# A change to a kernel

A Trainium2 kernel in raw Bass. Each change is traced through the code before it is run; then its result is given, and at the end why.

## The inputs

From the reference program:

~~~python
kernel_name = 'mk_xattn_ffn_d4_seqx_r8_860b36'
~~~

The reference program's inputs, by name, type and shape:

~~~text
x: float32 [16, 64, 256]
ctx_2048: float32 [16, 64, 256]
mask_BxSxS2_ff0: float32 [16, 64, 64]
L0_ffn_w1: float32 [1024, 256]
L0_ffn_w2: float32 [256, 1024]
L1_ffn_gate_w: float32 [256, 8]
L1_ffn_w_gate: float32 [8, 256, 176]
L1_ffn_w_up: float32 [8, 256, 176]
L1_ffn_w_down: float32 [8, 176, 256]
L1_ffn_sw_gate: float32 [256, 352]
L1_ffn_sw_up: float32 [256, 352]
L1_ffn_sw_down: float32 [352, 256]
L2_xattn_gamma: float32 []
L2_ffn_router_w: float32 [256, 32]
L2_ffn_router_bias: float32 [32]
L2_ffn_w_gate: float32 [32, 256, 128]
L2_ffn_w_up: float32 [32, 256, 128]
L2_ffn_w_down: float32 [32, 128, 256]
L2_ffn_sw_gate: float32 [256, 256]
L2_ffn_sw_up: float32 [256, 256]
L2_ffn_sw_down: float32 [256, 256]
L3_xattn_wq: float32 [256, 256]
L3_xattn_bq: float32 [256]
L3_xattn_wk: float32 [256, 256]
L3_xattn_bk: float32 [256]
L3_xattn_wv: float32 [256, 256]
L3_xattn_bv: float32 [256]
L3_xattn_wo: float32 [256, 256]
L3_xattn_bo: float32 [256]
L3_ffn_gate_w: float32 [16, 256]
L3_ffn_sgate_w: float32 [1, 256]
L3_ffn_w13: float32 [16, 352, 256]
L3_ffn_w2: float32 [16, 256, 176]
L3_ffn_shared_gate_up_w: float32 [1408, 256]
L3_ffn_shared_down_w: float32 [256, 704]
~~~

## The kernel

This version passes the check below. Parts that the changes do not touch are left out, as marked.

~~~python
import numpy as np
from contextlib import ExitStack
import concourse.bass as bass
from concourse import mybir
F32 = mybir.dt.float32
F32R = mybir.dt.float32r
BF16 = mybir.dt.bfloat16
ALU = mybir.AluOpType
ACT = mybir.ActivationFunctionType
AX = mybir.AxisListType
P = 128
B, S, D = 16, 64, 256
T = B * S
NI = T // P
NK = D // P
# ... lines 16 to 21 left out
        self.eng, self.sem, self.count = eng, sem, 0
# ... lines 23 to 29 left out
    def sb(self, name, shape, dt=F32):
        return self.ctx.enter_context(self.nc.sbuf_tensor(f"{self.name}_{name}", shape, dt))
# ... lines 32 to 39 left out
    def sem(self, name):
        handle = self.nc.alloc_semaphore(f"{self.name}_{name}")
        Stage.held.append(handle)
        return handle
# ... lines 44 to 66 left out
def bc(ap, *dims):
    return bass.AP(ap.tensor, ap.offset, [list(ap.ap[0])] + [list(d) for d in dims])
class Norm:
    def __init__(self, st, x, xn, groups=((0, NI),), with_shift=False):
# ... lines 71 to 124 left out
    def apply(self, i):
        self.nc.vector.tensor_scalar(self.xn[:, i, :], self.x[:, i, :], self.mv[:, i, 0:1], self.root[:, i:i + 1],
                                     ALU.subtract, ALU.mult).then_inc(self.xn_ready, 1)
# ... lines 128 to 139 left out
class Parts:
    def __init__(self, st, tag, src, late, part=None):
        self.nc, self.src, self.late = st.nc, src, late
        self.part = st.sb(f"{tag}_part", [P, 3, NI, D], BF16) if part is None else part
# ... lines 144 to 149 left out
    def ready(self, eng, part, g):
        eng.wait_ge(*self.pick((self.hi_ready, self.mid_ready, self.lo_ready)[part], g))
    def high(self, g):
        t = slice(*CUTS[g])
        self.nc.scalar.activation(self.part[:, 0, t, :], self.src[:, t, :],
                                  ACT.Copy).then_inc(self.pick(self.hi_ready, g)[0], 1)
    def mid(self, act, g):
        t = slice(*CUTS[g])
        act.wait_ge(*self.pick(self.rest_ready, g))
        self.nc.scalar.activation(self.part[:, 1, t, :], self.src[:, t, :],
                                  ACT.Copy).then_inc(self.pick(self.mid_ready, g)[0], 1)
    def take_high(self, eng, tt, g):
        t = slice(*CUTS[g])
        eng.wait_ge(*self.pick(self.hi_ready, g))
        tt(self.src[:, t, :], self.src[:, t, :], self.part[:, 0, t, :],
           ALU.subtract).then_inc(self.pick(self.rest_ready, g)[0], 1)
    def take_mid(self, eng, tt, g):
        t = slice(*CUTS[g])
        eng.wait_ge(*self.pick(self.mid_ready, g))
        tt(self.part[:, 2, t, :], self.src[:, t, :], self.part[:, 1, t, :],
           ALU.subtract).then_inc(self.pick(self.lo_ready, g)[0], 1)
    def all_on_vector(self, dve, g):
        t, v = slice(*CUTS[g]), self.nc.vector
        v.tensor_copy(self.part[:, 0, t, :], self.src[:, t, :]).then_inc(self.hi_ready[1], 1)
        self.take_high(dve, v.tensor_tensor, g)
        dve.wait_ge(*self.pick(self.rest_ready, g))
        v.tensor_copy(self.part[:, 1, t, :], self.src[:, t, :]).then_inc(self.mid_ready[1], 1)
# ... lines 177 to 229 left out
class UnitKeys:
# ... lines 231 to 278 left out
    def high(self, act, g):
        act.wait_ge(self.scaled, g + 1)
        self.nc.scalar.activation(self.m.unit_part[:, 0, self.pair(g), :], self.keys[:, self.pair(g), :],
                                  ACT.Copy).then_inc(self.hi_ready, 1)
    def take_high(self, pool, g):
        src = self.keys[:, self.pair(g), :]
        pool.wait_ge(self.hi_ready, g + 1)
        self.nc.gpsimd.tensor_tensor(src, src, self.m.unit_part[:, 0, self.pair(g), :],
                                     ALU.subtract).then_inc(self.rest_ready, 1)
    def mid(self, act, g):
        act.wait_ge(self.rest_ready, g + 1)
        self.nc.scalar.activation(self.m.unit_part[:, 1, self.pair(g), :], self.keys[:, self.pair(g), :],
                                  ACT.Copy).then_inc(self.mid_ready, 1)
    def take_mid(self, pool, g):
        pool.wait_ge(self.mid_ready, g + 1)
        self.nc.gpsimd.tensor_tensor(self.m.unit_part[:, 2, self.pair(g), :], self.keys[:, self.pair(g), :],
                                     self.m.unit_part[:, 1, self.pair(g), :], ALU.subtract).then_inc(self.lo_ready, 1)
def store_unit_keys(sp, m, stored):
    for c in range(CH):
        for part in range(3):
            dst = bass.AP(m.k_unit.tensor, m.k_unit.offset + (3 * c + part) * HEADS * D,
                          [[3 * CH * HEADS * D, B], [D, HEADS], [1, D]])
            sp.dma_start(dst, m.unit_part[:, part, c, :]).then_inc(stored, 16)
def place_last_attention(m):
    flat = m.v[:].rearrange("p b n -> p (b n)")
    def part(at, n):
# ... lines 305 to 308 left out
    m.w_largest, m.w_deq, m.w_factor = [part(4 * NK * D + NK * T + 4 * n, 2) for n in range(3)]
# ... lines 310 to 379 left out
        n, at = divmod(c, CHUNKS // 2)
# ... lines 381 to 396 left out
class Front:
# ... lines 398 to 413 left out
        at = m.unit_part_at
# ... lines 415 to 438 left out
    def split_high(self, eng, copy, t):
        eng.wait_ge(self.first_loaded[t], 16)
        copy(self.first_hi[t][:], self.first_raw[t][:]).then_inc(self.first_hi_ready, 1)
    def split_low(self, pool, t):
        pool.wait_ge(self.first_hi_ready, t + 1)
        self.nc.gpsimd.tensor_tensor(self.first_lo[t][:], self.first_raw[t][:], self.first_hi[t][:],
                                     ALU.subtract).then_inc(self.first_lo_ready, 1)
# ... lines 446 to 482 left out
    def copy(self, eng, copy, g, bank):
        lo, hi = self.groups[g]
        eng.wait_ge(self.turned, g + 1)
        copy(self.x_t[:, :, lo * P:hi * P],
             bank[:, 0:NK * (hi - lo) * P].rearrange("p (k n) -> p k n", k=NK)).then_inc(self.x_t_ready, 1)
    def part(self, tile, g):
        lo, hi = self.groups[g]
        c, at = lo // 4, lo % 4 * P
        return tile[:].rearrange("p (k c) n -> p k c n", c=2)[:, :, c, at:at + (hi - lo) * P]
    def high(self, eng, copy, g):
        lo, hi = self.groups[g]
        eng.wait_ge(self.x_t_ready, g + 1)
        copy(self.part(self.x_hi, g), self.x_t[:, :, lo * P:hi * P]).then_inc(self.x_hi_ready, 1)
    def low(self, dve, g):
        lo, hi = self.groups[g]
        dve.wait_ge(self.x_hi_ready, g + 1)
        self.nc.vector.tensor_tensor(self.part(self.x_lo, g), self.x_t[:, :, lo * P:hi * P], self.part(self.x_hi, g),
                                     ALU.subtract).then_inc(self.x_lo_ready, 1)
# ... lines 501 to 525 left out
def attention(nc, m, a, layer, front, o):
# ... lines 527 to 532 left out
    with ExitStack() as ctx:
        st = Stage(nc, ctx, f"a{layer}")
# ... lines 535 to 562 left out
        one = st.sb("one", [P, 1])
# ... lines 564 to 566 left out
            m.same = st.sb("same", [P, P])
# ... lines 568 to 600 left out
        with nc.Block() as block:
            @block.sync
            def _(sp):
                def store_q(g, b2):
# ... lines 605 to 607 left out
                    for i in range(lo, hi):
                        dst = bass.AP(m.q_parts.tensor, m.q_parts.offset + (i * 2 + b2) * 3 * CH * ROW,
                                      [[D, HEADS * CH], [CH * ROW, 3], [1, D]])
                        sp.dma_start(dst, parts.part[64 * b2:64 * b2 + 64, :, i, :]).then_inc(q_stored[g][b2], 16)
                def store_k(g):
# ... lines 613 to 615 left out
                    for i in range(lo, hi):
                        dst = bass.AP(m.k_plain.tensor, m.k_plain.offset + i * 6 * CH * ROW,
                                      [[D, P], [2 * CH * ROW, 3], [1, D]])
                        sp.dma_start(dst, key_parts.part[:, :, i, :]).then_inc(k_stored[g], 16)
# ... lines 620 to 660 left out
                if layer == 0:
# ... lines 662 to 664 left out
                    sp.dma_start(m.ident[:], a["ident"]).then_inc(ident_loaded, 16)
                    sp.dma_start(m.gamma[:, 0:1], bass.AP(a["gamma"].tensor, 0, [[0, P], [1, 1]])).then_inc(ident_loaded, 16)
# ... lines 667 to 770 left out
            def _(pe):
# ... lines 772 to 813 left out
                def weigh(b, quarter, turns):
                    odd, t = quarter // 2, quarter % 2
                    if t == 0:
                        pe.wait_ge(exp_done, PAIRS * b + 2 * (odd + 1))
                    if quarter == 0:
                        if b >= 1:
                            pe.wait_ge(out_copied, b)
                        if with_max and turns > 0:
                            pe.wait_ge(neg_copied, turns)
                        if layer == 0 and b == 0:
                            pe.wait_ge(m.v_spread, 2)
                            pe.wait_ge(m.v_ones, 4)
                    for j in range(4):
                        h = j + 4 * odd
                        at = (t * HEADS + h) * 32
                        last = nc.tensor.matmul(p_out[32 * j:32 * j + 32, 0:D],
                                                m.v[:, b, at:at + 32], probs[b % 2][:, h, t, :],
                                                start=(quarter == 0), stop=(quarter == 3))
                    if quarter == 3:
                        last.then_inc(weighed, 1)
# ... lines 834 to 905 left out
            def _(act):
                def spread_v(odd):
# ... lines 908 to 910 left out
                    nc.scalar.activation(v_columns(odd, 2 * odd, 1), src, ACT.Copy).then_inc(m.v_spread, 1)
                def copy_neg(b):
# ... lines 913 to 915 left out
                    nc.scalar.activation(neg_t[b % 3][:], p_out[0:3 * HEADS, D:2 * D], ACT.Copy).then_inc(neg_copied, 1)
# ... lines 917 to 927 left out
                def copy_out(b):
# ... lines 929 to 931 left out
                    nc.scalar.activation(out[b % OUTS][:], p_out[:, 0:D], ACT.Copy).then_inc(out_copied, 1)
# ... lines 933 to 1056 left out
            def _(dve):
                link = Link(dve, chain)
                tt = nc.vector.tensor_tensor
                def take_max(n):
# ... lines 1061 to 1064 left out
                    nc.vector.tensor_reduce(maxes[b % 3][:, :, h],
                                            p_max[:, n % 3, :].rearrange("p (t d) -> p t d", t=NK),
                                            axis=AX.X, op=ALU.max, negate=True).then_inc(max_taken, 1)
# ... lines 1068 to 1110 left out
                if with_max:
                    for n in range(B * HEADS):
                        if n == 6:
                            if layer == 0:
                                dve.wait_ge(ident_loaded, 32)
                                nc.vector.tensor_copy(m.ident_bf[:], m.ident[:]).then_inc(ident_ready, 1)
# ... lines 1117 to 1137 left out
                else:
                    copy = nc.vector.tensor_copy
# ... lines 1140 to 1175 left out
            def _(pool):
                tt = nc.gpsimd.tensor_tensor
                def split_max(b):
                    top, s = maxes[b % 3][:], neg[b % 2]
# ... lines 1180 to 1183 left out
                    tt(s[:, :, 0, :], top, one_b, ALU.mult).then_inc(neg_hi, 1)
                    pool.wait_ge(neg_hi, b + 1)
                    tt(rest[:], top, s[:, :, 0, :], ALU.subtract).then_inc(neg_rest, 1)
# ... lines 1187 to 1189 left out
                    tt(s[:, :, 2, :], rest[:], s[:, :, 1, :], ALU.subtract).then_inc(neg_split, 1)
# ... lines 1191 to 1289 left out
        self.experts, self.top, self.hidden = experts, top, hidden
# ... lines 1291 to 1297 left out
        at = (t - self.shared_tiles) * P
# ... lines 1299 to 1313 left out
def rank_top(nc, link, padded, eight, picked, n, top, between=lambda: None):
    for i in range(NI):
        last = nc.vector.max(eight[:, i, :], padded[:, i, :])
# ... lines 1317 to 1321 left out
        last = nc.vector.match_replace(picked[:, i, :], eight[:, i, :], padded[:, i, :], PAD)
    link(last)
def mixture(nc, m, a, layer, front, o):
# ... lines 1325 to 1329 left out
    with ExitStack() as ctx:
        st = Stage(nc, ctx, f"f{layer}")
# ... lines 1332 to 1339 left out
        shifted = st.sem("shifted")
# ... lines 1341 to 1455 left out
        with nc.Block() as block:
            @block.sync
            def _(sp):
# ... lines 1459 to 1474 left out
                if layer == 2:
                    src = a["router_bias"]
                    sp.dma_start(bias[:], bass.AP(src.tensor, src.offset, [[0, P], [1, E]])).then_inc(loaded, 16)
# ... lines 1478 to 1690 left out
            def _(act):
                def split_up(t, width=SUMS):
# ... lines 1693 to 1696 left out
                    nc.scalar.activation(up_hi[slot(t, 2)][:, 0:width], w_up[slot(t, 2)][:, 0:width],
                                         ACT.Copy).then_inc(up_hi_ready, 1)
                def split_down(t):
                    act.wait_ge(down_loaded[slot(t, 2)], uses(t, 2) * 16 + 16)
                    wait(act, down_done, t, 1, -1)
                    nc.scalar.activation(down_hi[slot(t, 2)][:], w_down[slot(t, 2)][:],
                                         ACT.Copy).then_inc(down_hi_ready, 1)
# ... lines 1704 to 1707 left out
                def early_high(t, c):
                    wait_weighed(act, t, c)
                    nc.scalar.activation(hid_parts(t, c)[0][:], weighed_of(t, c)[:],
                                         ACT.Copy).then_inc(hid_hi_done, 1)
# ... lines 1712 to 1720 left out
                def copy_m1(t):
                    wait(act, m1_done, t, 1, 1 - FIRST)
                    nc.scalar.activation(m1_copy, p_a[slot(t, 2)][:], ACT.Copy).then_inc(m1_copied, 1)
                def copy_m7(t):
                    wait(act, m7_done, t, 1, 1 - FIRST)
                    nc.scalar.activation(m7_copy, p_cc[:], ACT.Copy).then_inc(m7_copied, 1)
                def copy_u2(t):
                    wait(act, m6_done, t, 1, 1 - FIRST)
                    nc.scalar.activation(u2_copy, p_a[slot(t, 2)][:], ACT.Copy).then_inc(u2_copied, 1)
                def high(t, c):
                    wait(act, hid_done, t, 2, c + 1 - PLAIN)
                    src = p_a[slot(t, 2)] if c else p_b
                    nc.scalar.activation(hid_hi[slot(t, 2)][c][:], src[:], ACT.Copy).then_inc(hid_hi_done, 1)
# ... lines 1734 to 1755 left out
                def score():
# ... lines 1757 to 1759 left out
                    else:
                        act.wait_ge(shifted, 1)
# ... lines 1762 to 1765 left out
                if layer == 3:
# ... lines 1767 to 1779 left out
                    for c in range(2):
                        nc.scalar.activation(coef[0][:, c * 512:(c + 1) * 512], p_c[c][:],
                                             ACT.Copy).then_inc(coef_loaded[0], 16)
                    act.wait_ge(coef_loaded[0], 32)
                    nc.scalar.activation(coef[1][:], coef[0][:], ACT.Copy).then_inc(coef_loaded[1], 32)
# ... lines 1785 to 1807 left out
                for n, at in enumerate(SUM_ORDER):
                    act.wait_ge(x_sum_ready, n + 1)
                    nc.scalar.activation(s_hi[:, at, :], x_sum[:, at, :], ACT.Copy).then_inc(x_sum_hi_ready, 1)
# ... lines 1811 to 1823 left out
                for o in range(NK):
                    nc.scalar.activation(y_t[:, o, 0:512], p_y[o][0][:], ACT.Copy).then_inc(y_copied, 1)
                act.wait_ge(y_done, 2)
                nc.scalar.activation(y_t[:, 0, 512:1024], p_y[0][1][:], ACT.Copy).then_inc(y_copied, 1)
            @block.gpsimd
            def _(pool):
                def split_up(t, width=SUMS):
                    wait(pool, up_hi_ready, t, 1, -1)
                    nc.gpsimd.tensor_tensor(up_lo[slot(t, 2)][:, 0:width], w_up[slot(t, 2)][:, 0:width],
                                            up_hi[slot(t, 2)][:, 0:width], ALU.subtract).then_inc(up_lo_ready, 1)
                def split_down(t):
                    wait(pool, down_hi_ready, t, 1, 1)
                    nc.gpsimd.tensor_tensor(down_lo[slot(t, 2)][:], w_down[slot(t, 2)][:], down_hi[slot(t, 2)][:],
                                            ALU.subtract).then_inc(down_lo_ready, 1)
                def sum_weights(t):
                    tile_w = w_up[slot(t, 2)]
                    pool.wait_ge(up_loaded[slot(t, 2)], uses(t, 2) * 16)
                    nc.gpsimd.tensor_tensor(blocks(tile_w, S3, 2, 3), blocks(tile_w, A11, 1, 3),
                                            blocks(tile_w, A21, 1, 3), ALU.subtract).then_inc(differed, 1)
# ... lines 1843 to 1900 left out
            def _(dve):
# ... lines 1902 to 1907 left out
                def early_low(t, c):
                    hi, lo = hid_parts(t, c)
                    dve.wait_ge(hid_hi_done, rank(t, c) + 1)
                    nc.vector.tensor_tensor(lo[:], weighed_of(t, c)[:], hi[:], ALU.subtract).then_inc(hid_lo_done, 1)
# ... lines 1912 to 1914 left out
                def sum_others():
                    nc.vector.scalar_tensor_tensor(x_sum[:, 0, :], x11, -1.0, x12, ALU.mult,
                                                   ALU.subtract).then_inc(x_sum_ready, 1)
                    dve.wait_ge(x_sum_ready, 2)
                    nc.vector.tensor_tensor(x_sum[:, 1, :], x_sum[:, 0, :], x22, ALU.subtract).then_inc(x_sum_ready, 1)
                    dve.wait_ge(x_sum_ready, 3)
                    nc.vector.tensor_tensor(x_sum[:, 3, :], x21, x_sum[:, 1, :], ALU.subtract).then_inc(x_sum_ready, 1)
                def low_sum(n):
                    dve.wait_ge(x_sum_hi_ready, n + 1)
                    at = SUM_ORDER[n]
                    nc.vector.tensor_tensor(s_lo[:, at, :], x_sum[:, at, :], s_hi[:, at, :],
                                            ALU.subtract).then_inc(x_sum_lo_ready, 1)
# ... lines 1927 to 1953 left out
                def weigh(t, c):
                    bank = p_a[slot(t, 2)] if c else p_b
                    if c == 0:
                        dve.wait_ge(coef_loaded[slot(t, 2)], uses(t, 2) * 32 + 32)
                    wait(dve, gated_done, t, 2, c + 1)
                    nc.vector.tensor_tensor(bank[:], bank[:], coef[slot(t, 2)][:, c * 512:(c + 1) * 512],
                                            ALU.mult).then_inc(hid_done, 1)
                def low(t, c):
                    src = p_a[slot(t, 2)] if c else p_b
                    wait(dve, hid_hi_done, t, 2, c + 1)
                    nc.vector.tensor_tensor(hid_lo[slot(t, 2)][c][:], src[:], hid_hi[slot(t, 2)][c][:],
                                            ALU.subtract).then_inc(hid_lo_done, 1)
# ... lines 1966 to 2013 left out
                def measure_weights():
# ... lines 2015 to 2020 left out
                    nc.vector.reciprocal(m.w_factor[:], m.w_deq[:]).then_inc(m.scale_ready, 1)
# ... lines 2022 to 2066 left out
                total_b = bass.AP(total[:].tensor, total[:].offset, [row, [1, NI], [0, E]])
                dve.wait_ge(front.logits_kept, n_kept)
                if layer != 2:
                    link(v.tensor_reduce(total[:], logits_sb[:, :, 0:E], axis=AX.X, op=ALU.max))
                    if layer == 3:
                        link(v.tensor_copy(by_token[:, :, E:E1], logits_sb[:, :, E:E1]))
                    v.tensor_tensor(sc, logits_sb[:, :, 0:E], total_b, ALU.subtract).then_inc(shifted, 1)
# ... lines 2074 to 2076 left out
                    link(v.tensor_reduce(total[:], sc, axis=AX.X, op=ALU.add))
# ... lines 2078 to 2080 left out
                    rank_top(nc, link, ranked, eight, picked, E, mx.top, first_gate)
# ... lines 2082 to 2084 left out
                else:
                    dve.wait_ge(scored, 1)
                    dve.wait_ge(loaded, 16)
                    bias_b = bass.AP(bias[:].tensor, bias[:].offset, [list(bias[:].ap[0]), [0, NI], [1, E]])
# ... lines 2089 to 2102 left out
                    for q in range(4):
                        part = ranked[:].rearrange("p i (g q) -> p i g q", q=4)[:, :, :, q]
                        last = v.tensor_tensor(part, part, g_picked[:, :, 0:GROUPS], ALU.mult)
# ... lines 2106 to 2108 left out
                    rank_top(nc, link, ranked, eight, picked, E, mx.top, third_gate)
                    link(v.tensor_scalar(picked[:], picked[:], PAD / 2, None, ALU.is_lt))
                    link(v.tensor_tensor(picked[:], picked[:], sc, ALU.mult))
                    link(v.tensor_reduce(total[:], picked[:], axis=AX.X, op=ALU.add))
# ... lines 2113 to 2143 left out
                weigh(NT - 1, 1)
# ... lines 2145 to 2154 left out
def turn_and_multiply(nc, st, src_bf, m, weights, n_out, emit):
# ... lines 2156 to 2182 left out
    def scalar(act, after=lambda i: None):
        for i in range(NI):
# ... lines 2185 to 2187 left out
            nc.scalar.activation(turned_sb[i % 2][:], p_t[i % 2][:], ACT.Copy).then_inc(copied, 1)
# ... lines 2189 to 2195 left out
def round_clip(nc, link, out, tmp, src, factor, low, high, last_inc=None):
# ... lines 2197 to 2200 left out
    if last_inc is None:
# ... lines 2202 to 2207 left out
def whole_numbers(act, nc, scalar, out, shifted, clipped, ready):
    def whole(i):
        act.wait_ge(clipped, i + 1)
        nc.scalar.activation(out[:, i, :], shifted[:, i, :], ACT.Copy, bias=-ROUND).then_inc(ready, 1)
# ... lines 2212 to 2222 left out
def ternary_feed_forward(nc, m, a):
    with ExitStack() as ctx:
        st = Stage(nc, ctx, "b0")
# ... lines 2226 to 2284 left out
        with nc.Block() as block:
# ... lines 2286 to 2353 left out
            def _(act):
# ... lines 2355 to 2367 left out
                def whole(i):
# ... lines 2369 to 2371 left out
                    nc.scalar.activation(hq[i % 2][:], h_scaled[i % 2][:], ACT.Copy, bias=-ROUND).then_inc(hq_by_act, 1)
                def copy_turned(i):
# ... lines 2374 to 2376 left out
                    nc.scalar.activation(h_turned[i % 2][:], p_t[i % 2][:], ACT.Copy).then_inc(h_copied, 1)
                nc.scalar.activation(junk[:, 0:1], m.ident[:, 0:1], ACT.Gelu)
# ... lines 2379 to 2395 left out
            def _(pool):
# ... lines 2397 to 2427 left out
                def center_late(i):
                    pool.wait_ge(power_in, i - FRONT + 2)
                    ts(xc[:, i, :], m.x[:, i, :], mv[:, i, 0:1], None, ALU.subtract).then_inc(by_pool, 1)
# ... lines 2431 to 2450 left out
            def _(dve):
# ... lines 2452 to 2461 left out
                def center(i):
                    link(v.tensor_scalar(xc[:, i, :], m.x[:, i, :], mv[:, i, 0:1], None, ALU.subtract))
                def find_largest(lo, hi):
                    v.tensor_reduce(largest[0][:, lo:hi], xc[:, lo:hi, :], axis=AX.X, op=ALU.max,
# ... lines 2466 to 2483 left out
                def find_largest_h(i):
                    dve.wait_ge(gelu2, i + 1)
                    v.tensor_reduce(largest[1][:, i:i + 1], h[:, i, :], axis=AX.X, op=ALU.max,
# ... lines 2487 to 2567 left out
XH, XC, L = 16, 16, 64
PAIR = 2 * XC + 2
# ... lines 2570 to 2575 left out
def quantized_attention(nc, m, a, front):
    with ExitStack() as ctx:
        st = Stage(nc, ctx, "c")
        raw, cond, wk, wv = m.raw, m.cond, m.wk, m.wv
        st.align()
        norm = Norm(st, m.x, m.xn, with_shift=True)
        w_whole = [st.sb(f"w_whole{n}", [P, NK, D], BF16) for n in range(2)]
        w_q = [st.sb(f"w_q{n}", [P, NK, D], BF16) for n in range(2)]
        w_s = st.sb("w_s", [P, D])
# ... lines 2585 to 2590 stand in the diff
        bk_own = st.sb("bk_own", [P, NK, 2])
        bq_own = st.sb("bq_own", [P, NK, 2])
        w_own = st.sb("w_own", [P, NK, 2])
        largest = st.sb("largest", [P, NI])
# ... lines 2595 to 2600 left out
        k_pairs = st.sb("k_pairs", [P, NK, B, 2, L])
# ... lines 2602 to 2609 left out
        s = [st.sb(f"s{n}", [P, XH, L]) for n in range(2)]
        probs_t = [st.sb(f"probs_t{n}", [P, 8, P]) for n in range(2)]
        y_sb = [st.sb(f"y{n}", [P, D]) for n in range(2)]
        top = [st.sb(f"top{n}", [P, XH]) for n in range(2)]
        inv = [st.sb(f"inv{n}", [P, 8, 2]) for n in range(2)]
        p_s = [st.ps(f"p_s{n}") for n in range(2)]
# ... lines 2616 to 2618 left out
        p_y = st.ps("p_y")
        p_t = ctx.enter_context(nc.psum_tensor("c_p_t", [P, 4 * D], BF16))
        p_k = [p_s[0], p_s[1], p_p[0], p_p[1]]
        p_v = [p_o, p_y]
# ... lines 2623 to 2628 stand in the diff
        own_ready = st.sem("own_ready")
        w_rounded = st.sem("w_rounded")
        w_whole_ready = st.sem("w_whole_ready")
        w_turned = st.sem("w_turned")
# ... lines 2633 to 2638 left out
        zeroed = st.sem("zeroed")
        x_clipped = st.sem("x_clipped")
        xq_ready = st.sem("xq_ready")
        x_turned_done = st.sem("x_turned_done")
        x_turned_copied = st.sem("x_turned_copied")
        q_done = st.sem("q_done")
        q_scaled = st.sem("q_scaled")
# ... lines 2646 to 2652 stand in the diff
        p_turned = st.sem("p_turned")
        p_copied = st.sem("p_copied")
        weighed = st.sem("weighed")
        inverted = st.sem("inverted")
# ... lines 2657 to 2664 left out
        def pair_of(n):
            return 4 * (n // 2 % 2) + 2 * (n // 4) + n % 2
        with nc.Block() as block:
            @block.sync
# ... lines 2669 to 2676 stand in the diff
                sp.wait_ge(m.scale_ready, 1)
                with nc.allow_non_contiguous_dma(reason="256 scales, once"):
                    for k in range(NK):
                        dst = m.scales[1:2, k * P:(k + 1) * P]
                        sp.dma_start(bass.AP(dst.tensor, dst.offset, [[1, P], [1, 1]]),
                                     m.w_deq[:, 1, k:k + 1]).then_inc(scale_stored, 16)
# ... lines 2683 to 2686 left out
                sp.dma_start(w_s[:], bass.AP(src.tensor, src.offset, [[0, P], [1, D]])).then_inc(scale_loaded, 16)
            @block.gpsimd
            def _(pool):
                nc.gpsimd.memset(v_pairs[:], 0.0).then_inc(zeroed, 1)
# ... lines 2691 to 2697 stand in the diff
                    pool.wait_ge(exped, i + 1)
                    nc.gpsimd.tensor_tensor(m.x[:, i, :], m.x[:, i, :], bias_o[:], ALU.add).then_inc(bo_added, 1)
                    if i in (4, 5):
# ... lines 2701 to 2706 left out
            def _(pe):
# ... lines 2708 to 2713 left out
                def values(b):
# ... lines 2715 to 2719 left out
                    for odd in range(2):
                        for k in range(NK):
                            last = nc.tensor.matmul(
                                bank[64 * odd:64 * odd + 64, at:at + P], cond[:, k, b * L:(b + 1) * L],
                                wv[:, k, :].rearrange("p (q s c) -> p q s c", s=2, c=XC)[:, :, odd, :],
# ... lines 2725 to 2752 left out
                def turn_q(i):
                    pe.wait_ge(q_scaled, i + 1)
                    for k in range(NK):
# ... lines 2756 to 2767 stand in the diff
                                rows = slice(64 * r, 64 * r + 64)
                                for b2 in range(2):
                                    last = nc.tensor.matmul(
# ... lines 2771 to 2778 stand in the diff
                        pe.wait_ge(k_copied, 4)
                        pe.wait_ge(k_by_vector, 4)
                    else:
                        pe.wait_ge(p_copied, 2 * i)
                    for n in range(2):
                        for pair in range(4 * n, 4 * n + 4):
                            last = nc.tensor.transpose(
                                p_p[n][:, pair % 4 * P:pair % 4 * P + P],
                                s[i % 2][:, 2 * pair:2 * pair + 2, :].rearrange("p h l -> p (h l)"), m.ident[:])
                        last.then_inc(p_turned, 1)
                def weigh(i):
                    pe.wait_ge(v_copied, 2 * (i // 2 + 1))
                    if i >= 1:
                        pe.wait_ge(o_done, i)
                    pe.wait_ge(p_copied, 2 * i + 2)
                    for pair in range(8):
                        at = pair_of(pair) * PAIR
                        for b2 in range(2):
                            last = nc.tensor.matmul(p_o[64 * b2:64 * b2 + 64, at:at + PAIR],
                                                    probs_t[i % 2][:, pair, 64 * b2:64 * b2 + 64],
                                                    v_pairs[:, 2 * i + b2, pair_of(pair), :], start=True, stop=True)
                    last.then_inc(weighed, 1)
                def turn_o(i):
                    pe.wait_ge(oq_ready, i + 1)
                    for k in range(NK):
                        at = 2 * D + k * P
                        last = nc.tensor.transpose(p_t[:, at:at + P], oq[:, i, k * P:(k + 1) * P], m.ident_bf[:])
                    last.then_inc(o_turned_done, 1)
# ... lines 2807 to 2829 left out
                turn_q(0)
# ... lines 2831 to 2834 left out
                turn_q(1)
# ... lines 2836 to 2839 left out
                turn_probs(0)
                turn_q(2)
                for i in range(NI + 2):
# ... lines 2843 to 2864 stand in the diff
                def copy_keys(g):
                    n, k2 = g // 2, g % 2
                    act.wait_ge(k_done, g + 1)
                    for h in range(2):
                        copy(k_pairs[:, k2, 8 * n:8 * n + 8, h, :], p_k[g][:].rearrange("p (b l) -> p b l", l=L),
                             ACT.Identity, bias=bk_own[:, k2, h:h + 1], scale=own[:, h:h + 1]).then_inc(k_copied, 1)
                def whole_weights(n):
                    act.wait_ge(w_rounded, n + 1)
                    copy(w_whole[n][:], raw[n][:], ACT.Copy, bias=-ROUND).then_inc(w_whole_ready, 1)
                def copy_weights(n):
                    act.wait_ge(w_turned, n + 1)
                    copy(w_q[n][:].rearrange("p k o -> p (k o)"), p_t[:, n * 512:(n + 1) * 512],
                         ACT.Copy).then_inc(w_copied, 1)
                def whole_x(i):
                    act.wait_ge(x_clipped, i + 1)
                    copy(xq[:, i, :], m.xn[:, i, :], ACT.Copy, bias=-ROUND).then_inc(xq_ready, 1)
                def copy_x(i):
# ... lines 2882 to 2884 left out
                    copy(x_turned[i % 2][:].rearrange("p k t -> p (k t)"), p_t[:, 0:D],
                         ACT.Copy).then_inc(x_turned_copied, 1)
                def scale_q(i):
# ... lines 2888 to 2890 left out
                    copy(q_sb[i % 2][:], p_q[:, 0:D], ACT.Copy, scale=deq[:, i:i + 1]).then_inc(q_scaled, 1)
                def copy_q(i):
                    act.wait_ge(q_turned, i + 1)
# ... lines 2894 to 2907 stand in the diff
                        act.wait_ge(p_turned, 2 * i + n + 1)
                        if i >= 2 and n == 0:
                            act.wait_ge(weighed, i - 1)
                        copy(probs_t[i % 2][:, 4 * n:4 * n + 4, :], p_p[n][:].rearrange("p (h t) -> p h t", h=4),
                             ACT.Copy).then_inc(p_copied, 1)
                def whole_o(i):
                    act.wait_ge(o_clipped, i + 1)
                    copy(oq[:, i, :], o[:, i, :], ACT.Copy, bias=-ROUND).then_inc(oq_ready, 1)
                def copy_o(i):
                    act.wait_ge(o_turned_done, i + 1)
                    if i >= 2:
                        act.wait_ge(y_done, i - 1)
# ... lines 2920 to 2930 stand in the diff
                    if i == NI // 2:
                        copy_weights(0)
                whole_x(0)
# ... lines 2934 to 2945 left out
                copy_probs(0)
# ... lines 2947 to 2949 left out
                for i in range(NI + 2):
                    if i + 3 < NI:
                        copy_x(i + 3)
# ... lines 2953 to 2970 stand in the diff
            def _(dve):
                v = nc.vector
                link = Link(dve, chain)
# ... lines 2974 to 2979 left out
                def scale_tokens(lo, hi):
                    t = slice(lo, hi)
                    link(v.tensor_reduce(largest[:, t], m.xn[:, t, :], axis=AX.X, op=ALU.max,
                                         apply_absolute_value=True))
                    token_scale(nc, link, largest[:, t], deq[:, t], factor[:, t])
                def copy_keys(g):
                    n, k2 = g // 2, g % 2
                    dve.wait_ge(k_done, g + 1)
                    for h in range(2):
                        v.tensor_scalar(k_pairs[:, k2, 8 * n:8 * n + 8, h, :],
                                        p_k[g][:].rearrange("p (b l) -> p b l", l=L), own[:, h:h + 1],
                                        bk_own[:, k2, h:h + 1], ALU.mult, ALU.add).then_inc(k_by_vector, 1)
                def copy_values(g):
                    dve.wait_ge(v_done, g + 1)
                    for odd in range(2):
                        part = slice(64 * odd, 64 * odd + 64)
                        b_v = bias_v[part, :]
                        b_v = bass.AP(b_v.tensor, b_v.offset + XC * odd,
                                      [list(b_v.ap[0]), [0, VALUES], [2 * XC, 8], [1, XC]])
                        v.tensor_tensor(v_pairs[part, VALUES * g:VALUES * g + VALUES, :, XC * odd:XC * odd + XC],
                                        p_v[BANK_OF[g]][part, :].rearrange("p (b q c) -> p b q c", b=VALUES, c=XC),
                                        b_v, ALU.add).then_inc(v_copied, 1)
                def quantize_x(i):
# ... lines 3003 to 3023 stand in the diff
                    r = inv[i % 2]
                    v.reciprocal(r[:], y[:, :, 2 * XC:PAIR]).then_inc(inverted, 1)
                    dve.wait_ge(inverted, i + 1)
                    for odd in range(2):
                        w = r[:, :, odd:odd + 1]
                        w = bass.AP(w.tensor, w.offset, [list(w.ap[0]), [2, 8], [0, XC]])
                        dst = o[:, i, :].rearrange("p (q s c) -> p q s c", s=2, c=XC)[:, :, odd, :]
                        last = v.tensor_tensor(dst, y[:, :, XC * odd:XC * odd + XC], w, ALU.mult)
                    last.then_inc(o_done, 1)
                def quantize_o(i):
                    dve.wait_ge(o_done, i + 1)
                    t = slice(i, i + 1)
                    link(v.tensor_reduce(o_largest[:, t], o[:, i, :], axis=AX.X, op=ALU.max,
# ... lines 3037 to 3050 left out
                v.tensor_tensor(bk_own[:], bc(bk[:], [1, NK], [0, 2]), bc(own[:, 0:2], [0, NK], [1, 2]),
# ... lines 3052 to 3056 left out
                for i in range(BY_VECTOR):
                    norm.apply(i)
                dve.wait_ge(norm.xn_ready, BY_VECTOR)
# ... lines 3060 to 3070 stand in the diff
                quantize_x(2)
                copy_keys(2)
                quantize_x(3)
                dve.wait_ge(zeroed, 3)
# ... lines 3075 to 3098 left out
def program(nc, a, out, stages):
    with ExitStack() as ctx:
        st = Stage(nc, ctx, "all")
# ... lines 3102 to 3105 left out
        m.ident = st.sb("ident", [P, P])
# ... lines 3107 to 3170 left out
def layout(inputs):
    f = np.float32
    I = {n: np.asarray(v) for n, v in inputs.items()}
# ... lines 3174 to 3176 left out
    arrays["ident"] = np.eye(P, dtype=f)
# ... lines 3178 to 3206 left out
    arrays["xk_b"], arrays["xq_b"] = I["L3_xattn_bk"].reshape(NK, P).T, I["L3_xattn_bq"].reshape(NK, P).T
    of_head = np.stack([p // XC % 2 == 0, p // XC % 2 == 1, p // (2 * XC) % 2 == 0, p // (2 * XC) % 2 == 1], 1)
    arrays["own"] = of_head.astype(f)
    arrays["cond"] = width_first(ctx.reshape(T, D).T)
    arrays["mask"] = tokens_in(I["mask_BxSxS2_ff0"])
# ... lines 3212 to 3228 left out
~~~

## The check

Each version is built for the chip and then run in the instruction-level simulator with its race detector on. The run must end, and the outputs must be finite and agree with the reference within bounds. A version can fail by a data race, a semaphore race, a deadlock, NaN or inf, wrong values, a read of memory that it has not written, or a refusal by the build. The simulator fills memory that was never written with NaN and refuses most reads of bytes that still belong to an earlier tile.

## Change 1, to the kernel above

~~~diff
--- before.py
+++ after.py
@@ -2585,6 +2585,9 @@
         bias_o = st.sb("bias_o", [P, D])
         bias_v = st.sb("bias_v", [P, D])
         mask = st.sb("mask", [P, NI, L])
+        mask_hi = st.sb("mask_hi", [P, NI, L], F32R)
+        mask_lo = st.sb("mask_lo", [P, NI, L], F32R)
+        ident_whole = st.sb("ident_whole", [P, P], F32R)
         own = st.sb("own", [P, 4])
         bk = st.sb("bk", [P, NK])
         bq = st.sb("bq", [P, NK])
@@ -2623,6 +2626,9 @@
         chain = st.sem("chain")
         own_loaded = st.sem("own_loaded")
         b_loaded = st.sem("b_loaded")
+        mask_loaded = st.sem("mask_loaded")
+        mask_rounded = st.sem("mask_rounded")
+        mask_split = st.sem("mask_split")
         scale_stored = st.sem("scale_stored")
         scale_loaded = st.sem("scale_loaded")
         bk_ready = st.sem("bk_ready")
@@ -2646,7 +2652,6 @@
         q_turned = st.sem("q_turned")
         q_copied = st.sem("q_copied")
         s_done = st.sem("s_done")
-        masked = st.sem("masked")
         topped = st.sem("topped")
         shifted = st.sem("shifted")
         exped = st.sem("exped")
@@ -2669,8 +2674,8 @@
             def _(sp):
                 for t, name in ((bk, "xk_b"), (own, "own")):
                     sp.dma_start(t[:], a[name]).then_inc(own_loaded, 16)
-                for t, name in ((bq, "xq_b"), (mask, "mask")):
-                    sp.dma_start(t[:], a[name]).then_inc(b_loaded, 16)
+                sp.dma_start(mask[:], a["mask"]).then_inc(mask_loaded, 16)
+                sp.dma_start(bq[:], a["xq_b"]).then_inc(b_loaded, 16)
                 for t, name in ((bias_v, "xv_b"), (bias_o, "xo_b")):
                     src = a[name]
                     sp.dma_start(t[:], bass.AP(src.tensor, src.offset, [[0, P], [1, D]])).then_inc(b_loaded, 16)
@@ -2691,7 +2696,10 @@
                 pool.wait_ge(zeroed, 1)
                 for odd in range(2):
                     nc.gpsimd.memset(v_pairs[64 * odd:64 * odd + 64, :, :, 2 * XC + odd], 1.0).then_inc(zeroed, 1)
-                pool.wait_ge(b_loaded, 4 * 16)
+                pool.wait_ge(zeroed, 3)
+                pool.wait_ge(mask_rounded, 2)
+                nc.gpsimd.tensor_tensor(mask_lo[:], mask[:], mask_hi[:], ALU.subtract).then_inc(mask_split, 1)
+                pool.wait_ge(b_loaded, 3 * 16)
                 pool.wait_ge(norm.xn_ready, BY_VECTOR)
                 pool.wait_ge(norm.xn_by_act, NI - BY_VECTOR)
                 for i in range(NI):
@@ -2756,12 +2764,19 @@
                         last = nc.tensor.transpose(p_q[:, D + k * P:D + (k + 1) * P], q_sb[i % 2][:, k * P:(k + 1) * P],
                                                    m.ident[:])
                     last.then_inc(q_turned, 1)
+                def add_mask(r, part, i):
+                    return nc.tensor.matmul(p_s[r][:], ident_whole[:], bc(part[:, i, :], [0, 8], [1, L]),
+                                            start=part is mask_hi, stop=part is mask_lo)
                 def scores(i):
                     pe.wait_ge(q_copied, i + 1)
                     pe.wait_ge(k_copied, 2 if i < NI // 2 else 4)
                     pe.wait_ge(k_by_vector, 2 if i < NI // 2 else 4)
-                    if i >= 1:
-                        pe.wait_ge(masked, 2 * i)
+                    if i == 0:
+                        pe.wait_ge(mask_split, 1)
+                    for r in range(2):
+                        if i >= 1:
+                            pe.wait_ge(shifted, 2 * i - 1 + r)
+                        add_mask(r, mask_hi, i)
                     for k in range(NK):
                         for j in range(2):
                             for r in range(2):
@@ -2771,8 +2786,9 @@
                                         p_s[r][64 * b2:64 * b2 + 64, (2 * k + j) * P:(2 * k + j + 1) * P],
                                         q_t[i % 2][rows, k, j, 64 * b2:64 * b2 + 64],
                                         k_pairs[rows, k, 2 * i + b2, :, :].rearrange("p h l -> p (h l)"),
-                                        start=True, stop=True)
-                    last.then_inc(s_done, 1)
+                                        start=False, stop=False)
+                    for r in range(2):
+                        add_mask(r, mask_lo, i).then_inc(s_done, 1)
                 def turn_probs(i):
                     pe.wait_ge(exped, i + 1)
                     if i == 0:
@@ -2843,22 +2859,23 @@
                     if i + 3 < NI:
                         turn_x(i + 3)
                         queries(i + 3)
+                    if i < NI:
+                        weigh(i)
+                    if i + 3 < NI:
+                        turn_q(i + 3)
+                    if i >= 2:
+                        turn_o(i - 2)
                     if i + 2 < NI:
                         scores(i + 2)
-                    if i < NI:
-                        weigh(i)
+                    if i + 1 < NI:
+                        turn_probs(i + 1)
                     if i < 2:
                         two_values(4 + 2 * i)
                         two_values(5 + 2 * i)
                     if i == 0:
                         turn_weights(1)
-                    if i + 3 < NI:
-                        turn_q(i + 3)
                     if i >= 2:
-                        turn_o(i - 2)
                         outputs(i - 2)
-                    if i + 1 < NI:
-                        turn_probs(i + 1)
             @block.scalar
             def _(act):
                 copy = nc.scalar.activation
@@ -2894,14 +2911,14 @@
                     if i == 0:
                         act.wait_ge(own_ready, 2)
                     if i >= 2:
-                        act.wait_ge(s_done, i - 1)
+                        act.wait_ge(s_done, 2 * i - 2)
                     for k in range(NK):
                         for j in range(2):
                             last = copy(q_t[i % 2][:, k, j, :], p_q[:, D + k * P:D + (k + 1) * P], ACT.Identity,
                                         bias=bq_own[:, k, j:j + 1], scale=w_own[:, k, j:j + 1])
                     last.then_inc(q_copied, 1)
                 def exps(i):
-                    act.wait_ge(shifted, i + 1)
+                    act.wait_ge(shifted, 2 * i + 2)
                     copy(s[i % 2][:], s[i % 2][:], ACT.Exp).then_inc(exped, 1)
                 def copy_probs(i):
                     for n in range(2):
@@ -2920,11 +2937,14 @@
                     copy(o_turned[i % 2][:].rearrange("p k t -> p (k t)"), p_t[:, 2 * D:3 * D],
                          ACT.Copy).then_inc(o_turned_copied, 1)
                 norm.table(act, m.ident)
+                copy(ident_whole[:], m.ident[:], ACT.Copy).then_inc(mask_rounded, 1)
                 norm.scalar(act)
                 act.wait_ge(own_loaded, 2 * 16)
                 act.wait_ge(bk_ready, 1)
                 copy_keys(0)
                 whole_weights(0)
+                act.wait_ge(mask_loaded, 16)
+                copy(mask_hi[:], mask[:], ACT.Copy).then_inc(mask_rounded, 1)
                 act.wait_ge(norm.shift_ready, 1)
                 for i in range(BY_VECTOR, NI):
                     norm.apply_by_act(i)
@@ -2953,18 +2973,18 @@
                         scale_q(i + 3)
                     if i + 1 < NI:
                         exps(i + 1)
-                    if i == 0:
-                        copy_weights(1)
                     if i >= 2:
                         copy_o(i - 2)
                     if i + 3 < NI:
                         copy_q(i + 3)
                     if i + 4 < NI:
                         whole_x(i + 4)
+                    if i + 1 < NI:
+                        copy_probs(i + 1)
+                    if i == 0:
+                        copy_weights(1)
                     if 1 <= i <= NI:
                         whole_o(i - 1)
-                    if i + 1 < NI:
-                        copy_probs(i + 1)
                     if i in (3, 4):
                         front.split_high(act, lambda out, src: copy(out, src, ACT.Copy), i - 3)
             @block.vector
@@ -3003,21 +3023,17 @@
                     round_clip_shifted(nc, link, m.xn[:, i, :], factor[:, i:i + 1], -127.0, 127.0, x_clipped)
                 def soften(i):
                     n = i % 2
-                    dve.wait_ge(s_done, i + 1)
                     if i >= 2:
                         dve.wait_ge(p_turned, 2 * (i - 1))
-                    m_i = mask[:, i, :]
-                    m_b = bass.AP(m_i.tensor, m_i.offset, [list(m_i.ap[0]), [0, 8], [1, L]])
                     for r in range(2):
-                        v.scalar_tensor_tensor(s[n][:, 8 * r:8 * r + 8, :],
-                                               p_s[r][:].rearrange("p (h l) -> p h l", h=8), XC ** -0.5,
-                                               m_b, ALU.mult, ALU.add).then_inc(masked, 1)
-                    dve.wait_ge(masked, 2 * i + 2)
-                    v.tensor_reduce(top[n][:], s[n][:], axis=AX.X, op=ALU.max).then_inc(topped, 1)
-                    dve.wait_ge(topped, i + 1)
-                    t = top[n][:]
-                    v.tensor_tensor(s[n][:], s[n][:], bass.AP(t.tensor, t.offset, [list(t.ap[0]), [1, XH], [0, L]]),
-                                    ALU.subtract).then_inc(shifted, 1)
+                        dve.wait_ge(s_done, 2 * i + r + 1)
+                        v.tensor_reduce(top[n][:, 8 * r:8 * r + 8], p_s[r][:].rearrange("p (h l) -> p h l", h=8),
+                                        axis=AX.X, op=ALU.max).then_inc(topped, 1)
+                    for r in range(2):
+                        dve.wait_ge(topped, 2 * i + r + 1)
+                        t = top[n][:, 8 * r:8 * r + 8]
+                        v.tensor_tensor(s[n][:, 8 * r:8 * r + 8, :], p_s[r][:].rearrange("p (h l) -> p h l", h=8),
+                                        bc(t, [1, 8], [0, L]), ALU.subtract).then_inc(shifted, 1)
                 def divide(i):
                     dve.wait_ge(weighed, i + 1)
                     y = p_o[:, 0:8 * PAIR].rearrange("p (q c) -> p q c", q=8)
@@ -3060,11 +3076,11 @@
                 scale_tokens(0, BY_VECTOR)
                 for i in range(BY_VECTOR):
                     quantize_x(i)
-                dve.wait_ge(b_loaded, 4 * 16)
-                v.tensor_tensor(bq_own[:], bc(bq[:], [1, NK], [0, 2]), bc(own[:, 2:4], [0, NK], [1, 2]),
-                                ALU.mult).then_inc(own_ready, 1)
-                v.tensor_tensor(w_own[:], bc(m.w_deq[:, 0, :], [1, NK], [0, 2]), bc(own[:, 2:4], [0, NK], [1, 2]),
-                                ALU.mult).then_inc(own_ready, 1)
+                dve.wait_ge(b_loaded, 3 * 16)
+                v.scalar_tensor_tensor(bq_own[:], bc(bq[:], [1, NK], [0, 2]), XC ** -0.5,
+                                       bc(own[:, 2:4], [0, NK], [1, 2]), ALU.mult, ALU.mult).then_inc(own_ready, 1)
+                v.scalar_tensor_tensor(w_own[:], bc(m.w_deq[:, 0, :], [1, NK], [0, 2]), XC ** -0.5,
+                                       bc(own[:, 2:4], [0, NK], [1, 2]), ALU.mult, ALU.mult).then_inc(own_ready, 1)
                 copy_keys(1)
                 dve.wait_ge(norm.xn_by_act, NI - BY_VECTOR)
                 scale_tokens(BY_VECTOR, NI)
~~~

### Trace

1. Hunks in order.
 - Allocation: `mask_hi`, `mask_lo` [P, 8, 64] F32R (2048 B per partition each), `ident_whole` [P, P] F32R (512 B).
 - Semaphores: `mask_loaded`, `mask_rounded`, `mask_split` added, `masked` removed.
 - SP: `mask` is counted on `mask_loaded`; `b_loaded` now gets bq, bias_v, bias_o.
 - Pool: writes `mask_lo`; its `b_loaded` wait becomes 48.
 - PE: `add_mask` opens and closes each group in `p_s[r]`; `scores` waits `shifted`; products lose start/stop; `s_done` rises by 2 per i.
 - PE loop: `weigh`, `turn_q`, `turn_o` move before `scores`; `turn_probs` moves before values, `turn_weights(1)` and `outputs`.
 - ACT: `copy_q` and `exps` thresholds doubled; `ident_whole` and `mask_hi` written; `copy_probs` moved earlier, `copy_weights(1)` after it.
 - DVE: `soften` reads `p_s` directly; `topped` and `shifted` rise by 2 per i; `bq_own` and `w_own` carry `XC ** -0.5`.

2. Space: 4608 B more per partition. The stage total is not printed, so no sum can be formed. Semaphores grow by two net; the total is likewise not printed.

3. Who writes the new operands? ACT runs `copy(ident_whole[:], m.ident[:], ACT.Copy)` (`mask_rounded` 1), then `act.wait_ge(mask_loaded, 16)` and `copy(mask_hi[:], ...)` (2). Pool waits `mask_rounded` 2, reads mask and mask_hi, all SBUF, and raises `mask_split`. PE waits `mask_split` 1 at i = 0, which carries all three writes. `m.ident` was loaded in an earlier stage. Every first read has its writer.

4. `b_loaded`: three DMAs give 48; both printed waits use `3 * 16`. A full count on three DMAs leaves nothing partial. `own_loaded` is untouched at 32.

5. Does the accumulation group survive? `add_mask(r, mask_hi, i)` has start true and writes 128 partitions x 512 columns, one whole 2 KiB bank. The Trainium skill's PSUM page says the start flag clears bits for bank x written quadrants, then sets them on the written columns. Products go to columns (2k+j)*128 for 0..3 and partitions 64*b2, all inside that area, with start false, so all add. `mask_lo` adds last with stop. Banks for r = 0 and r = 1 are separate, so neither start clears the other group. In the products, row half r writes only `p_s[r]`, so their row tiles 0 and 64 never share a bank. The broadcast moving operand is [0, 8], [1, 64] = 512 columns, within the limit.

6. Values: the old result was 0.25 * score + mask. Now q_t = p_q * (0.25 * w_deq * own) + 0.25 * bq * own, so the product is already scaled; 0.25 is exact. Identity times mask gives mask_hi + mask_lo in every head column, the same layout as the old `m_b`. An infinite mask entry would turn into NaN through inf - inf in `mask_lo`; the mask's values are not printed. A finite mask of ordinary size splits into two parts with little loss.

7. `p_s` reuse. Soften(0): `s_done` 1 permits reduce r = 0, 2 permits r = 1; `topped` 1, 2; `shifted` 1, 2. scores(1) waits 1 for r = 0 and 2 for r = 1. For i = 4: waits 7 and 8, which soften(3) produces. For i = 7: 13 and 14 from soften(6). DVE's last read of each bank is the subtraction carrying that increment, so no write overtakes it. At i = 0 the key copies out of `p_s[0]` and `p_s[1]` are covered by `k_copied` 2 and `k_by_vector` 2.

8. DVE legality: `tensor_tensor` has one PSUM input and one SBUF input `top`, output in SBUF. `bc(t, [1, 8], [0, L])` keeps the slice offset. `top` is read after `topped` 2i+r+1. Rewriting s[n] and top[n] at i = 2 comes after `p_turned` 2, that is turn_probs(0), which follows exps(0) and therefore both subtractions of soften(0). `reduce` writes top before the s wait matters; the wait precedes both.

9. ACT thresholds: exps(i) waits 2i+2, so both halves are shifted. copy_q(2) waits `s_done` 2, copy_q(7) waits 12 = end of scores(5), the last user of q_t[1]. MATMULs complete in program order on PE, so the closing mask matmul covers the products.

10. Could the PE reorder deadlock? In iteration i, turn_probs(i+1) now precedes `two_values(4 + 2 * i)`. If DVE copied those values before soften(i+1), a cycle would form. The old order ran scores(i+2), with `wait_ge(masked, 2 * i)` on soften(i+1), ahead of those values; DVE therefore already had soften(i+1) before them and before divide(i). That cycle closes. weigh(i) needs o_done i and turn_o(i-2) needs `whole_o(i-2)`, queued on ACT in iteration i-1. Whether DVE places divide(i-1) and quantize_o(i-2) before soften(i+2) lies in left-out DVE loop lines; a natural iteration order satisfies it.

11. ACT side, i = 0: copy_x(3), scale_q(3), exps(1), copy_q(3), whole_x(4), copy_probs(1), copy_weights(1). PE: turn_x(3), queries(3), weigh(0), turn_q(3), scores(2), turn_probs(1), values, turn_weights(1). Orders match. i = 4: copy_o(2), copy_q(7), copy_probs(5) against turn_q(7), turn_o(2), scores(6), turn_probs(5). ACT asks copy_o before copy_q, PE supplies turn_q before turn_o; both come without waiting on the later ACT work. At i = 8 and 9 only outputs remain.

12. `p_t` is one 2 KiB bank. Formerly copy_weights(1) preceded whole_x(4) on ACT, so `xq_ready` 5 implied that the bank read was over before turn_x(4). Now whole_x(4) precedes copy_weights(1), so PE could start turn_x(4) into columns 0:256 while ACT reads 512:1024, a same-bank conflict. The waits inside `turn_x` are left out; only an explicit `w_copied` or like wait there closes it. This remains open. turn_o(0) is safe: it needs whole_o(0), queued behind copy_weights(1). turn_x(6) and turn_x(7) follow `outputs(0)` and `outputs(1)`, which have to consume o_turned.

13. `p_p` and `p_o`: turn_probs(i+1) waits `p_copied` 2(i+1), and weigh(i) waits `o_done` i; the moves change neither. Key copies from `p_p` are covered by the i = 0 waits in turn_probs.

14. Weighing: the printed counters, groups, scaling and buffer reuse all close. The riskiest new access is the mask matmul into `p_s[r]`, closed by `pe.wait_ge(shifted, 2 * i - 1 + r)`. The leading open risk is the `p_t` bank at turn_x(4), then an unseen DVE order and extreme mask values. No printed line proves a fault, so the forecast is a pass with moderate confidence.

Verdict before the run: it passes the check (chance of passing: 66 in 100).

### Result

The version passed the check. It also gave the right result on a Trainium2 chip.

## Why change 1 passed

A near version failed with a data race:

~~~text
RaceCondition: Serialization hazard (Pool instruction with Q7 core 0 writing SBUF partitions 64-79 then Pool instruction with Q7 core 4 writing SBUF partitions 64-79): the earlier instruction is Pool instruction #589 and engine Pool is only synchronized with Pool instructions through #587 when the current instruction issues; two Q7 cores both reading, or both writing, the same 16 SBUF partitions at the same time can corrupt data and hang the Pool engine (seen on trn2 hardware). Make the Pool engine wait for the earlier instruction's completion before it issues the current one.
Earlier instruction:
[cut]
~~~

From that version to this one (the hunks that bear on the fault; 5 others are left out):

~~~diff
--- before.py
+++ after.py
@@ -2697,4 +2697,5 @@
                 for odd in range(2):
                     nc.gpsimd.memset(v_pairs[64 * odd:64 * odd + 64, :, :, 2 * XC + odd], 1.0).then_inc(zeroed, 1)
+                pool.wait_ge(zeroed, 3)
                 pool.wait_ge(mask_rounded, 2)
                 nc.gpsimd.tensor_tensor(mask_lo[:], mask[:], mask_hi[:], ALU.subtract).then_inc(mask_split, 1)
~~~

The weakest place is the new Pool `tensor_tensor` that writes `mask_lo[:]`. It sits right behind the loop that memsets `v_pairs[64 * odd:64 * odd + 64, ...]`. With odd = 1 the memset starts at partition 64, so Q7 core 0 writes 64-79. `mask_lo[:]` starts at 0, so core 4 writes 64-79. The buffers differ, but the cores overlap in partitions.

The rule comes from the message: two cores both writing the same 16 partitions can corrupt data and hang Pool. The GPSIMD page adds that consecutive Pool instructions are no barrier between cores.

`pool.wait_ge(zeroed, 3)` keeps it right: the whole memset gives 1, the two half memsets 2 and 3. The near version lacks that line. Its waits are `zeroed` 1, ahead of the loop, and `mask_rounded` 2, raised by ACT, which orders no Pool memset. Pool #589 is likely the odd = 1 memset; synchronization through #587 fits the wait on `zeroed` 1.

In the kernel before the change the next Pool compute was the `bias_o` add, behind `pool.wait_ge(exped, i + 1)`. That likely covered the memsets through `dve.wait_ge(zeroed, 3)`, if soften(0) comes later on DVE; that order is left out.

The trace in hindsight. The forecast was right, but the trace missed the riskiest place. Step 3 followed the data into `mask_lo` and never compared it with the memset before it on Pool; the added `pool.wait_ge(zeroed, 3)` appears nowhere.

Step 11 is false: "At i = 8 and 9 only outputs remain". PE also runs turn_o(6) and turn_o(7), and ACT runs copy_o(6), copy_o(7) and, at i = 8, whole_o(7).

Step 14 is false: "The riskiest new access is the mask matmul". It is the Pool write of `mask_lo`.

Steps 7 to 9 recount correctly. Steps 10 and 12 rested on left-out lines, and step 6 on unseen mask values. The pass settles them for the simulator: no deadlock, no reported `p_t` conflict, no NaN. The chip run gave the right result.

To carry over. When a Pool compute instruction is added behind another whose operand starts at a different partition, map each Q7 core from both start partitions.
